# A change to a kernel

A Trainium2 kernel in raw Bass. Each change is traced through the code before it is run; then its result is given, and at the end why.

## The inputs

From the reference program:

~~~python
kernel_name = 'mk_seq_postln_d1_jaxref_r4_48e3b0'
~~~

The reference program's inputs, by name, type and shape:

~~~text
L0_attn_x: float32 [1, 2048, 512]
L0_attn_w_q: float32 [512, 512]
L0_attn_w_k: float32 [512, 512]
L0_attn_w_v: float32 [512, 512]
L0_attn_w_o: float32 [512, 512]
L0_ffn_w_gate: int8 [512, 2048]
L0_ffn_w_up: int8 [512, 2048]
L0_ffn_w_down: int8 [2048, 512]
L0_ffn_s_gate: float32 [2048]
L0_ffn_s_up: float32 [2048]
L0_ffn_s_down: float32 [512]
~~~

## The kernel

This version passes the check below. Parts that the changes do not touch are left out, as marked.

~~~python
from contextlib import ExitStack
import concourse.bass as bass
from concourse import mybir
ALU = mybir.AluOpType
ACT = mybir.ActivationFunctionType
AX_X = mybir.AxisListType.X
F32 = mybir.dt.float32
F32R = mybir.dt.float32r
BF16 = mybir.dt.bfloat16
I8 = mybir.dt.int8
I32 = mybir.dt.int32
P = 128
# ... lines 13 to 15 left out
HD = 32
KC = C // P
HG = P // HD
G = C // P
BLK = 512
NB = T // BLK
TB = BLK // P
QGRP = 128
SCALE = float(HD) ** -0.5
# ... lines 25 to 27 left out
MROW = 3 * HD
# ... lines 29 to 32 left out
def quantize_tile(dve, nc, raw, quant, sign, small, step, base, sign_done, nth, signs):
    nc.vector.tensor_reduce(small[:, 0:4], raw.rearrange("p (g c) -> p g c", c=QGRP), AX_X, ALU.add,
                            apply_absolute_value=True).then_inc(step, 1)
    dve.wait_ge(step, base + 1)
    nc.vector.tensor_scalar(small[:, 4:8], small[:, 0:4], 1.0 / QGRP, W_EPS, ALU.mult, ALU.max).then_inc(step, 1)
    dve.wait_ge(step, base + 2)
    nc.vector.tensor_scalar(small[:, 8:12], small[:, 4:8], 0.5, None, ALU.mult).then_inc(step, 1)
    dve.wait_ge(step, base + 3)
    dve.wait_ge(sign_done, nth)
    for g in range(C // QGRP):
        cols = slice(g * QGRP, (g + 1) * QGRP)
        last = nc.vector.tensor_scalar(quant[:, cols], quant[:, cols], small[:, 8 + g:9 + g], None, ALU.is_gt)
    last.then_inc(step, 1)
    dve.wait_ge(step, base + 4)
    for g in range(C // QGRP):
        cols = slice(g * QGRP, (g + 1) * QGRP)
        last = nc.vector.scalar_tensor_tensor(quant[:, cols], quant[:, cols], small[:, 4 + g:5 + g], sign[:, cols],
                                              ALU.mult, ALU.mult)
    last.then_inc(signs, 1)
def project_program(nc, x, w_qkv, w_o, rope, parts, v_all, wo_hi, wo_lo, ident, spare):
    NT = 3 * G
    NP = 2 * G + TB
    NR = 2 * G
    with ExitStack() as ctx:
        def sb(name, shape, dt):
            return ctx.enter_context(nc.sbuf_tensor("pj_" + name, shape, dt))
        def sem(name):
            return ctx.enter_context(nc.semaphore("pj_" + name))
# ... lines 61 to 70 left out
        turned = sb("turned", [P, 2, BLK], F32)
# ... lines 72 to 74 left out
        ps_t = ctx.enter_context(nc.psum_tensor("pj_ps_t", [P, KC, BLK], F32))
        ps_o = ctx.enter_context(nc.psum_tensor("pj_ps_o", [P, 4, BLK], F32))
        ident_zero, ident_ready, passed = sem("ident_zero"), sem("ident_ready"), sem("passed")
        w_loaded, w_sign, wo_sign = [sem(f"w_loaded{j}") for j in range(4)], sem("w_sign"), sem("wo_sign")
        w_step, w_signs, w_sub, w_ste = sem("w_step"), sem("w_signs"), sem("w_sub"), sem("w_ste")
        w_turned, w_hi_done, w_lo_done = sem("w_turned"), sem("w_hi_done"), sem("w_lo_done")
        wo_loaded, wo_step, wo_signs, wo_sub, wo_ste = (
            sem("wo_loaded"), sem("wo_step"), sem("wo_signs"), sem("wo_sub"), sem("wo_ste"))
        wo_turned, wo_hi_done, wo_lo_done = sem("wo_turned"), sem("wo_hi_done"), sem("wo_lo_done")
        x_loaded, rope_loaded = sem("x_loaded"), sem("rope_loaded")
        x_turned, x_hi_done, x_lo_done = sem("x_turned"), sem("x_hi_done"), sem("x_lo_done")
        prod_ready, prod_copied = sem("prod_ready"), sem("prod_copied")
        turn_done, cos_done, sin_done, rope_done = sem("turn_done"), sem("cos_done"), sem("sin_done"), sem("rope_done")
        split_hi, split_lo, stored = sem("split_hi"), sem("split_lo"), [sem(f"stored{i}") for i in range(4)]
# ... lines 89 to 91 left out
        def tiles(eng, first, then):
            def body(i, last):
                for j in range(4):
                    if not (last and j + LEAD >= 4):
                        first(i * 4 + (j + LEAD), (j + LEAD) % 4)
                    then(i * 4 + j, j)
            for n in range(LEAD):
                first(n, n)
# ... lines 100 to 102 left out
        with nc.Block() as block:
            @block.sync
            def _(sp):
# ... lines 106 to 109 left out
                for s in stored:
                    sp.sem_inc(s, 16)
# ... lines 112 to 120 left out
                def body(b, last):
                    for i in range(NR):
                        if i == 4 and not last:
# ... lines 124 to 127 left out
                    if not last:
# ... lines 129 to 139 left out
            def _(pool):
# ... lines 141 to 147 left out
                pool.sem_inc(w_ste, W4)
                pool.sem_inc(wo_ste, O1)
                pool.sem_inc(split_lo, O4)
                nc.gpsimd.memset(ident[:], 0.0).then_inc(ident_zero, 1)
                pool.wait_ge(ident_zero, 1)
                nc.gpsimd.affine_select(out=ident[:], in_=ident[:], compare_op=ALU.not_equal, fill=1.0, base=0,
# ... lines 154 to 157 left out
                with pool.Fori(0, NB) as b:
# ... lines 159 to 164 left out
                    for i in range(NR):
                        pool.wait_ge(prod_copied, b * NP + (O4 + i + 1))
                        pool.wait_ge(rope_done, b * NR + (i + 1))
                        nc.gpsimd.tensor_tensor(by_cos[:, i % 2, :], proj[:, i % 2, :], rope_t[:, 0, :],
                                                ALU.mult).then_inc(cos_done, 1)
# ... lines 170 to 173 left out
            def _(pe):
                pe.sem_inc(w_turned, W4)
                pe.sem_inc(x_turned, KC4)
                pe.sem_inc(wo_turned, O1)
                pe.wait_ge(ident_ready, 1)
                with pe.Fori(0, NT // 4) as i:
                    for j in range(4):
                        pe.wait_ge(w_ste, i * 4 + (W4 + j + 1))
                        pe.wait_ge(w_lo_done, i * 4 + (j + 1))
                        for k in range(KC):
                            last = nc.tensor.transpose(ps_t[:, j, k * P:(k + 1) * P],
                                                       w_q[:, j, 0, k * P:(k + 1) * P], ident[:])
                        last.then_inc(w_turned, 1)
                pe.wait_ge(w_lo_done, NT + W4)
                with pe.Fori(0, NB) as b:
                    pe.wait_ge(x_loaded, b * 16 + 16)
                    pe.wait_ge(wo_lo_done, b + O1)
                    for k in range(KC):
                        pe.wait_ge(x_lo_done, b * KC + (k + 1))
                        for t in range(TB):
                            last = nc.tensor.transpose(ps_t[:, k, t * P:(t + 1) * P],
                                                       x_nat[:, t, k * P:(k + 1) * P], ident[:])
                        last.then_inc(x_turned, 1)
                    for i in range(NP):
# ... lines 198 to 202 left out
                        for n, (w, m) in enumerate(terms):
                            for k in range(KC):
# ... lines 205 to 207 left out
                                if i < NR:
                                    lhs, rhs = w[:, i, k, :], m[:, k, :]
                                else:
                                    lhs, rhs = w[:, k, (i - NR) * P:(i - NR + 1) * P], m[:, 2 * G:3 * G, k, :]
                                last = nc.tensor.matmul(ps_o[:, i % 4, :], lhs, rhs,
                                                        start=(n == 0 and k == 0), stop=(n == 2 and k == KC - 1))
                        last.then_inc(prod_ready, 1)
                        if i == WO_AT:
                            pe.wait_ge(wo_ste, b + (O1 + 1))
                            for k in range(KC):
                                last = nc.tensor.transpose(ps_t[:, 0, k * P:(k + 1) * P],
                                                           w_q[:, 0, 0, k * P:(k + 1) * P], ident[:])
                            last.then_inc(wo_turned, 1)
            @block.scalar
            def _(act):
                act.sem_inc(prod_copied, O4)
# ... lines 224 to 228 left out
                def high_weights(n, j):
                    act.wait_ge(w_turned, n + (W4 + 1))
                    nc.scalar.activation(wt_hi[:, n, :, :], ps_t[:, j, :].rearrange("p (k c) -> p k c", c=P),
                                         ACT.Copy).then_inc(w_hi_done, 1)
                tiles(act, sign, high_weights)
                with act.Fori(0, NB) as b:
                    for k in range(KC):
                        act.wait_ge(x_turned, b * KC + (KC4 + k + 1))
                        nc.scalar.activation(xt_hi[:, k, :], ps_t[:, k, :], ACT.Copy).then_inc(x_hi_done, 1)
# ... lines 238 to 241 left out
                    def high(i):
                        act.wait_ge(rope_done, b * NR + (R2 + i + 1))
                        act.wait_ge(stored[i % 4], b * (16 * NR // 4) + 16 * (i // 4 + 1))
                        nc.scalar.activation(split[:, i % 4, 0, :], rotated[:, i % 2, :], ACT.Copy).then_inc(split_hi, 1)
                    for i in range(NP):
                        act.wait_ge(prod_ready, b * NP + (i + 1))
                        if i < NR:
                            act.wait_ge(rope_done, b * NR + (i + 1))
                            nc.scalar.activation(proj[:, i % 2, :], ps_o[:, i % 4, :],
                                                 ACT.Copy).then_inc(prod_copied, 1)
                        else:
                            nc.scalar.activation(v_all[:, b * TB + (i - NR), :], ps_o[:, i % 4, :],
                                                 ACT.Copy).then_inc(prod_copied, 1)
                        if 1 <= i <= NR:
                            high(i - 1)
                        if i == WO_AT + 1:
                            act.wait_ge(wo_turned, b + (O1 + 1))
                            nc.scalar.activation(wo_hi[:, b, :, :], ps_t[:, 0, :].rearrange("p (k c) -> p k c", c=P),
                                                 ACT.Copy).then_inc(wo_hi_done, 1)
            @block.vector
            def _(dve):
                dve.sem_inc(w_lo_done, W4)
                dve.sem_inc(wo_lo_done, O1)
                dve.sem_inc(x_lo_done, KC4)
                dve.sem_inc(rope_done, R2)
# ... lines 267 to 275 left out
                swap = [(r + HD // 2) % HD for r in range(HD)]
                with dve.Fori(0, NB) as b:
# ... lines 278 to 285 left out
                    for i in range(NR):
                        dve.wait_ge(prod_copied, b * NP + (O4 + i + 1))
                        dve.sem_inc(passed, 1)
                        nc.vector.stream_shuffle(turned[:, i % 2, :], proj[:, i % 2, :], swap).then_inc(turn_done, 1)
                        dve.wait_ge(turn_done, b * NR + (i + 1))
                        nc.vector.tensor_tensor(turned[:, i % 2, :], turned[:, i % 2, :], rope_t[:, 1, :],
                                                ALU.mult).then_inc(sin_done, 1)
                        dve.wait_ge(sin_done, b * NR + (i + 1))
                        dve.wait_ge(cos_done, b * NR + (i + 1))
                        if i >= 2:
                            dve.wait_ge(split_lo, b * NR + (O4 + i - 1))
                        nc.vector.tensor_tensor(rotated[:, i % 2, :], by_cos[:, i % 2, :], turned[:, i % 2, :],
                                                ALU.add).then_inc(rope_done, 1)
                        if i == WO_AT + 2:
                            dve.wait_ge(wo_hi_done, b + 1)
                            nc.vector.tensor_tensor(wo_lo[:, b, :, :], ps_t[:, 0, :].rearrange("p (k c) -> p k c", c=P),
                                                    wo_hi[:, b, :, :].bitcast(F32), ALU.subtract).then_inc(wo_lo_done, 1)
AU = [16 * (b + 1) for b in range(NB)]
# ... lines 304 to 353 stand in the diff
            return ctx.enter_context(nc.sbuf_tensor("at_" + name, shape, dt))
        def sem(name):
            return ctx.enter_context(nc.semaphore("at_" + name))
# ... lines 357 to 363 stand in the diff
        ones = sb("ones", [P, HD], F32)
        part_max = sb("part_max", [P, 2, TB * HG, NB], F32)
# ... lines 366 to 372 stand in the diff
        ps_y = ctx.enter_context(nc.psum_tensor("at_ps_y", [P, BLK], F32))
        ps_l = ctx.enter_context(nc.psum_tensor("at_ps_l", [P, BLK], F32))
        const_step, consts_ready, ones_rows = sem("const_step"), sem("consts_ready"), sem("ones_rows")
        q_loaded = [sem(f"q_loaded{b}") for b in range(NB)]
        k_loaded = [sem(f"k_loaded{b}") for b in range(NB)]
        v_loaded = [sem(f"v_loaded{b}") for b in range(NB)]
        unit_ready, unit_drained = sem("unit_ready"), sem("unit_drained")
        max_step, max_ready, max_turned, max_placed = (
# ... lines 381 to 388 stand in the diff
        def passes(eng, body):
            with eng.Fori(0, G - 1) as g:
                body(g, False)
            body(G - 1, True)
        def before(m):
            return PH + ORDINAL[m]
        with nc.Block() as block:
            @block.gpsimd
            def _(pool):
                nc.gpsimd.memset(tail[:], 0.0).then_inc(const_step, 1)
                nc.gpsimd.memset(strip[:], 0.0).then_inc(const_step, 1)
                pool.wait_ge(const_step, 2)
                for r in range(2):
                    nc.gpsimd.affine_select(out=tail[:], in_=tail[:], compare_op=ALU.not_equal, fill=1.0,
                                            base=-MROW - r, pattern=[[-2, HG]], channel_multiplier=1).then_inc(const_step, 1)
                    pool.wait_ge(const_step, 3 + r)
                nc.gpsimd.memset(turn_in[:], 0.0).then_inc(consts_ready, 1)
                nc.gpsimd.memset(ones[:], 1.0).then_inc(consts_ready, 1)
                nc.gpsimd.affine_select(out=strip[:], in_=strip[:], compare_op=ALU.is_ge, fill=LOWEST, base=BLK - P,
                                        pattern=[[-1, BLK]], channel_multiplier=1).then_inc(consts_ready, 1)
                def body(g, last):
# ... lines 410 to 422 stand in the diff
            @block.sync
            def _(sp):
                def load(stack, b, w, g, order, done):
                    for r, part in enumerate(order):
                        src = parts[w, g, b].rearrange("(j d) r t -> d j r t", d=HD)[:, :, part, :]
                        sp.dma_start(stack[r * HD:(r + 1) * HD].bitcast(F32), src).then_inc(done, 16)
                def load_q(g, b):
                    load(q_stack[:, b, :, :], b, 0, g, (0, 0, 1), q_loaded[b])
                def load_k(g, b):
                    load(k_stack[:, :, b * BLK:(b + 1) * BLK], b, 1, g, (0, 1, 0), k_loaded[b])
                def load_v(g, b):
                    sp.dma_start(v_grp[:, b * TB:(b + 1) * TB, :],
                                 v_all[:, b * TB:(b + 1) * TB, bass.ds(g * P, P)]).then_inc(v_loaded[b], 16)
                for b in range(NB):
                    load_q(0, b)
                    load_k(0, b)
# ... lines 439 to 454 stand in the diff
                    if len(ring) >= 2:
                        s, per, v = ring[-2]
                        pe.wait_ge(s, g * per + v)
                def unit(g, gq, m, u, drained):
                    j, qt, c = units(m)[u]
                    if u == 0:
                        pe.wait_ge(q_loaded[m], gq * LOADS + LOADS)
                    if u % (TB * HG) == 0:
                        pe.wait_ge(k_loaded[c], gq * LOADS + LOADS)
                    wait_bank(g)
                    w = BLK if c < m else (qt + 1) * P
                    nc.tensor.matmul(ps_m[:, len(ring) % 2, 0:w],
                                     q_stack[0:MROW, m, j, qt * P:(qt + 1) * P],
                                     k_stack[0:MROW, j, c * BLK:c * BLK + w], start=True, stop=True).then_inc(unit_ready, 1)
                    ring.append((unit_drained, NA, drained))
                def turn_maxima(g, m, n):
                    wait_bank(g)
                    pe.wait_ge(max_ready, g * NB + n)
                    for qt in range(TB):
                        last = nc.tensor.transpose(ps_m[:, len(ring) % 2, qt * P:(qt + 1) * P],
                                                   turn_in[:, m % 2, qt, :], ident[:])
                    last.then_inc(max_turned, 1)
                    ring.append((max_placed, NB, n))
                for m in range(PH):
                    for u in range(AU[m]):
                        unit(0, 0, m, u, (m * AU[0]) + u + 1)
                    turn_maxima(0, m, m + 1)
                pe.wait_ge(ones_rows, 2)
                def body(g, last):
                    del ring[:]
                    ring.extend([(unit_drained, NA, U0), (max_placed, NB, PH)])
                    drained = U0
                    for step in pass_order(last):
# ... lines 488 to 495 stand in the diff
                            lo = first_query(t)
                            for j in (2 * pair, 2 * pair + 1):
                                last_mm = nc.tensor.matmul(ps_s[:, j, lo:BLK], k_stack[:, j, i * P:(i + 1) * P],
                                                           q_stack[:, b, j, lo:BLK], start=True, stop=True)
# ... lines 500 to 521 stand in the diff
                            _, m, u = step
                            drained += 1
                            unit(g, g if m >= 2 else g + 1, m, u, drained)
                        elif kind == "turn":
                            turn_maxima(g, step[1], before(step[1]) + 1)
                passes(pe, body)
            @block.scalar
            def _(act):
                def place_maxima(g, m, n, r):
                    act.wait_ge(max_turned, g * NB + n)
# ... lines 532 to 538 stand in the diff
                place_maxima(0, 0, 1, AU[0])
                place_maxima(0, 1, 2, AU[0] + 1 + AU[1])
                def body(g, last):
                    r = 0
                    for step in pass_order(last):
                        if step[0] == "scores":
                            _, t, pair = step
# ... lines 546 to 560 stand in the diff
                            place_maxima(g, step[1], before(step[1]) + 1, r)
                            r += 1
                passes(act, body)
# ... lines 564 to 569 stand in the diff
                dve.wait_ge(consts_ready, 3)
                def drain_unit(g, m, u, r, drained, spilled):
                    j, qt, c = units(m)[u]
                    dve.wait_ge(unit_ready, g * NA + drained)
                    out = part_max[:, m % 2, qt * HG + j, c:c + 1]
                    if c < m:
                        nc.vector.tensor_reduce(out, ps_m[:, r % 2, :], AX_X, ALU.max).then_inc(unit_drained, 1)
                    else:
                        w = (qt + 1) * P
                        if len(spilled) >= 2:
                            dve.wait_ge(unit_drained, g * NA + spilled[-2])
                        dve.sem_inc(passed, 1)
                        nc.vector.tensor_tensor_reduce(spill[:, len(spilled) % 2, 0:w], ps_m[:, r % 2, 0:w],
                                                       strip[:, BLK - w:BLK], 1.0, LOWEST, ALU.add, ALU.max,
                                                       out).then_inc(unit_drained, 1)
                        spilled.append(drained)
                def finish_maxima(g, m, n, drained):
# ... lines 587 to 593 left out
                    to = turn_in[:, buf, :, MROW:MROW + 2 * HG].rearrange("p t (j r) -> p t j r", r=2)
                    hi = neg_max_hi[:, buf, :].bitcast(F32).rearrange("p (t j) -> p t j", j=HG)
                    nc.vector.tensor_copy(to[:, :, :, 0], hi)
                    nc.vector.tensor_tensor(to[:, :, :, 1], neg_max[:, buf, :].rearrange("p (t j) -> p t j", j=HG), hi,
                                            ALU.subtract).then_inc(max_ready, 1)
                spilled, drained = [], 0
                for m in range(PH):
                    for u in range(AU[m]):
                        drained += 1
                        drain_unit(0, m, u, drained - 1 + m, drained, spilled)
                    finish_maxima(0, m, m + 1, drained)
                def body(g, last):
                    r, drained, spilled = 0, U0, []
                    for step in pass_order(last):
                        kind = step[0]
                        if kind == "max":
                            drained += 1
                            drain_unit(g, step[1], step[2], r, drained, spilled)
                            r += 1
                        elif kind == "finish":
# ... lines 614 to 630 stand in the diff
    with ExitStack() as ctx:
        def sb(name, shape, dt):
            return ctx.enter_context(nc.sbuf_tensor("op_" + name, shape, dt))
        def sem(name):
            return ctx.enter_context(nc.semaphore("op_" + name))
        w_i8 = sb("w_i8", [P, 2, INTER // 4], I32)
        y_hi = sb("y_hi", [P, 2, KC, P], F32R)
        y_lo = sb("y_lo", [P, 2, KC, P], F32R)
        x_in = sb("x_in", [P, 2, C], F32)
        res = sb("res", [P, 2, C], F32)
        stats = sb("stats", [P, 2, 6], F32)
        mean_var = sb("mean_var", [P, 2, 2], F32)
        var_eps = sb("var_eps", [P, 2], F32)
        rstd = sb("rstd", [P, 2], F32)
        half = sb("half", [P, 1], F32)
        ps_o = ctx.enter_context(nc.psum_tensor("op_ps_o", [P, 2, C], F32))
        ffn_loaded, ffn_done = [sem("ffn_loaded0"), sem("ffn_loaded1")], sem("ffn_done")
        x_loaded = [sem("xin_loaded0"), sem("xin_loaded1")]
        half_set, passed = sem("half_set"), sem("passed")
        y_hi_done, y_lo_done, out_ready = sem("y_hi_done"), sem("y_lo_done"), sem("out_ready")
        res_done, stats_done, var_done, rstd_done, x1_done = (
            sem("res_done"), sem("stats_done"), sem("var_done"), sem("rstd_done"), sem("x1_done"))
        B2 = 2
        with nc.Block() as block:
            @block.sync
            def _(sp):
# ... lines 657 to 667 left out
            def _(pool):
# ... lines 669 to 675 left out
            def _(pe):
                pe.sem_inc(out_ready, B2)
                with pe.Fori(0, TT // 2) as i:
                    for j in range(2):
                        pe.wait_ge(res_done, i * 2 + (j + 1))
                        pe.wait_ge(y_hi_done, i * 2 + (j + 1))
                        for n, (y, w) in enumerate(((y_hi, wo_hi), (y_hi, wo_lo), (y_lo, wo_hi))):
                            if n == 2:
                                pe.wait_ge(y_lo_done, i * 2 + (j + 1))
                            for k in range(KC):
                                last = nc.tensor.matmul(ps_o[:, j, :], y[:, j, k, :], w[:, :, k, :],
                                                        start=(n == 0 and k == 0), stop=(n == 2 and k == KC - 1))
                        last.then_inc(out_ready, 1)
            @block.scalar
            def _(act):
                act.sem_inc(ffn_done, B2)
                with act.Fori(0, NCH // 2) as i:
                    for j in range(2):
                        act.wait_ge(out_ready, i * 2 + (j + 1))
                        nc.scalar.activation(y_hi[:, j, :, :], y_all[:, :, bass.ds((i * 2 + j) * P, P)],
                                             ACT.Copy).then_inc(y_hi_done, 1)
                        act.wait_ge(ffn_loaded[j], i * 16 + 16)
                        nc.scalar.activation(w_ffn_sb[:, i * 2 + j, :], w_i8[:, j, :].bitcast(I8), ACT.Copy).then_inc(ffn_done, 1)
                for t in range(NCH, TT):
                    act.wait_ge(out_ready, t + 1)
                    nc.scalar.activation(y_hi[:, t % 2, :, :], y_all[:, :, t * P:(t + 1) * P],
                                         ACT.Copy).then_inc(y_hi_done, 1)
            @block.vector
            def _(dve):
                dve.sem_inc(res_done, B2)
                dve.sem_inc(x1_done, B2)
                with dve.Fori(0, TT // 2) as i:
# ... lines 708 to 711 left out
                    for j in range(2):
# ... lines 713 to 720 left out
                        dve.sem_inc(passed, 1)
# ... lines 722 to 725 left out
                    for j in range(2):
                        dve.wait_ge(rstd_done, i * 2 + (j + 1))
                        nc.vector.tensor_scalar(x1_all[:, i * 2 + j, :], res[:, j, :], mean_var[:, j, 0:1], rstd[:, j:j + 1],
                                                ALU.subtract, ALU.mult).then_inc(x1_done, 1)
def ffn_program(nc, scales, s_down, out, x1_all, w_ffn_sb, ident, spare, x1t_hi, x1t_lo):
    with ExitStack() as ctx:
        def sb(name, shape, dt):
            return ctx.enter_context(nc.sbuf_tensor("ff_" + name, shape, dt))
        def sem(name):
            return ctx.enter_context(nc.semaphore("ff_" + name))
# ... lines 736 to 751 left out
        ps_gu = ctx.enter_context(nc.psum_tensor("ff_ps_gu", [P, 2, 2, BLK], F32))
        ps_d = ctx.enter_context(nc.psum_tensor("ff_ps_d", [P, TB, C], F32))
        consts_loaded, half_set, passed = sem("consts_loaded"), sem("half_set2"), sem("passed")
        blk_loaded, x1_turned, x1_hi_done, x1_lo_done = (
            sem("blk_loaded"), sem("x1_turned"), sem("x1_hi_done"), sem("x1_lo_done"))
        gate_ready, up_ready, gate_done, fuse_done, fuse_hi_done, fuse_lo_done, down_done = (
            sem("gate_ready"), sem("up_ready"), sem("gate_done"), sem("fuse_done"), sem("fuse_hi_done"),
            sem("fuse_lo_done"), sem("down_done"))
        z_scaled, z_done, stats_done, var_done, rstd_done, result_done, stored = (
            sem("z_scaled"), sem("z_done"), sem("stats_done2"), sem("var_done2"), sem("rstd_done2"),
            sem("result_done"), [sem(f"stored{t}") for t in range(TB)])
# ... lines 763 to 770 left out
        with nc.Block() as block:
            @block.sync
            def _(sp):
                for t in range(TB):
                    sp.sem_inc(stored[t], 16)
                sp.dma_start(s_gu[:], scales).then_inc(consts_loaded, 16)
                sp.dma_start(s_dn[:], s_down.unsqueeze(0).to_broadcast([P, C])).then_inc(consts_loaded, 16)
# ... lines 778 to 790 left out
            def _(pool):
                pool.sem_inc(fuse_lo_done, B2)
                nc.gpsimd.memset(half[:], -0.5).then_inc(half_set, 1)
                pool.wait_ge(half_set, 1)
                def invert(n):
                    pool.wait_ge(var_done, n)
                    nc.gpsimd.tensor_tensor(rstd[:], var_eps[:], half[:], ALU.pow).then_inc(rstd_done, 1)
                def body(b, first):
                    for o in range(NO):
# ... lines 800 to 803 left out
                        if o == NORM_AT[2] and not first:
                            invert(b)
                blocks(pool, body)
                invert(NB)
            @block.tensor
            def _(pe):
                pe.sem_inc(down_done, B2)
                def down(o, base):
                    pe.wait_ge(fuse_hi_done, base + (o + 1))
                    for n, f in enumerate((fuse_hi, fuse_lo)):
                        if n == 1:
                            pe.wait_ge(fuse_lo_done, base + (B2 + o + 1))
                        for t in range(TB):
                            last = nc.tensor.matmul(ps_d[:, t, :], f[:, o % 2, t * P:(t + 1) * P], w_down[:, o, :],
                                                    start=(o == 0 and n == 0), stop=(o == NO - 1 and n == 1))
                    last.then_inc(down_done, 1)
                def body(b, first):
                    pe.wait_ge(blk_loaded, b * 16 + 16)
                    for k in range(KC):
                        if not first:
                            pe.wait_ge((gate_done, fuse_done)[k // 2], b * NO + (k % 2 + 1))
                        for t in range(TB):
                            last = nc.tensor.transpose(ps_gu[:, k // 2, k % 2, t * P:(t + 1) * P],
                                                       x1_blk[:, t, k * P:(k + 1) * P], ident[:])
                        last.then_inc(x1_turned, 1)
                    if not first:
                        down(NO - 1, b * NO - NO)
                    for o in range(NO):
                        for s, (w, ready, free) in enumerate(((w_gate, gate_ready, gate_done), (w_up, up_ready, fuse_done))):
# ... lines 833 to 835 left out
                            for n, m in enumerate((x1t_hi, x1t_lo)):
                                for k in range(KC):
                                    if o == 0 and s == 0:
                                        pe.wait_ge((x1_hi_done, x1_lo_done)[n], b * KC + (k + 1))
                                    last = nc.tensor.matmul(ps_gu[:, s, o % 2, :], w[:, k, o * P:(o + 1) * P], m[:, k, :],
                                                            start=(n == 0 and k == 0), stop=(n == 1 and k == KC - 1))
                            last.then_inc(ready, 1)
# ... lines 843 to 849 left out
            def _(act):
                act.sem_inc(gate_done, B2)
                act.wait_ge(consts_loaded, 32)
                def body(b, first):
                    for k in range(KC):
                        act.wait_ge(x1_turned, b * KC + (k + 1))
                        nc.scalar.activation(x1t_hi[:, k, :], ps_gu[:, k // 2, k % 2, :], ACT.Copy).then_inc(x1_hi_done, 1)
                    for o in range(NO):
                        act.wait_ge(gate_ready, b * NO + (o + 1))
                        act.wait_ge(fuse_done, b * NO + (o + 1))
                        nc.scalar.activation(gate[:, o % 2, :], ps_gu[:, 0, o % 2, :], ACT.Silu,
                                             scale=s_gu[:, 0, o:o + 1]).then_inc(gate_done, 1)
                        act.wait_ge(fuse_done, b * NO + (B2 + o + 1))
                        act.wait_ge(down_done, b * NO + (o + 1))
                        nc.scalar.activation(fuse_hi[:, o % 2, :], fuse[:, o % 2, :], ACT.Copy).then_inc(fuse_hi_done, 1)
                blocks(act, body)
            @block.vector
            def _(dve):
                dve.sem_inc(z_scaled, TB)
                dve.sem_inc(fuse_done, B2)
                dve.wait_ge(consts_loaded, 32)
                def scale_down(n):
# ... lines 872 to 874 left out
                    for t in range(TB):
                        nc.vector.tensor_tensor(z[:, t, :], ps_d[:, t, :], s_dn[:], ALU.mult).then_inc(z_scaled, 1)
# ... lines 877 to 882 left out
                def aggregate(n):
                    dve.wait_ge(stats_done, n * (2 * TB) + TB)
                    dve.sem_inc(passed, 1)
# ... lines 886 to 889 left out
                def normalise(n, t):
# ... lines 891 to 894 left out
                    nc.vector.tensor_scalar(result[:, t, :], z[:, t, :], mean_var[:, t, 0:1], rstd[:, t:t + 1],
                                            ALU.subtract, ALU.mult).then_inc(result_done, 1)
                def body(b, first):
# ... lines 898 to 901 left out
                    if not first:
                        scale_down(b - 1)
                    for o in range(NO):
# ... lines 905 to 907 left out
                        nc.vector.scalar_tensor_tensor(fuse[:, o % 2, :], ps_gu[:, 1, o % 2, :], s_gu[:, 1, o:o + 1],
                                                       gate[:, o % 2, :], ALU.mult, ALU.mult).then_inc(fuse_done, 1)
                        if not first:
                            for at, step in zip(NORM_AT, (add_residual, statistics, None, normalise)):
                                if at <= o < at + TB and step:
                                    step(b - 1, o - at)
# ... lines 914 to 923 left out
def build(nc, x, w_qkv, w_o, rope, w_ffn, scales, s_down, out):
    xt = x.rearrange("(t p) c -> t p c", p=P)
    with ExitStack() as ctx:
        def sb(name, shape, dt):
            return ctx.enter_context(nc.sbuf_tensor(name, shape, dt))
        ident = sb("ident", [P, P], F32)
        y_all = sb("y_all", [P, G, T], F32)
        parts = nc.dram_tensor("parts", (2, G, NB, P, 2, BLK), F32, kind="Internal").ap()
# ... lines 932 to 942 left out
def kernel(**inputs):
# ... lines 944 to 948 left out
    inv_freq = np.float32(1) / np.power(np.float32(10000), np.arange(HD // 2, dtype=np.float32) / np.float32(HD // 2))
# ... lines 950 to 952 left out
    rope = np.tile(rope, (HG, 1, 1))
# ... lines 954 to 967 left out
    args = {n: nc.dram_tensor(n, a.shape, mybir.dt.from_np(a.dtype), kind="ExternalInput").ap() for n, a in arrays.items()}
    out = nc.dram_tensor("out", (T, C), F32, kind="ExternalOutput").ap()
# ... lines 970 to 972 left out
~~~

## The check

Each version is built for the chip and then run in the instruction-level simulator with its race detector on. The run must end, and the outputs must be finite and agree with the reference within bounds. A version can fail by a data race, a semaphore race, a deadlock, NaN or inf, wrong values, a read of memory that it has not written, or a refusal by the build. The simulator fills memory that was never written with NaN and refuses most reads of bytes that still belong to an earlier tile. The race detector takes semaphore waits and drains, with what follows from them, as order. Queue order serves between TensorE's matmuls and transposes, except in the row-tile case below; on another engine it does not order a compute instruction's write after an earlier compute instruction's read, whatever the distance. It also counts as data races, when nothing orders them, two engines on one PSUM bank and 32-partition quadrant, reads included; two matmuls from different row tiles of one tiling mode into one bank and quadrant; and two Pool instructions in which different Q7 cores both read or both write the same 16 partitions, the cores being counted from each operand's start partition. A wait on an engine's compute instruction covers its earlier compute instructions. Most reads of SBUF or PSUM bytes last written under another tensor's name are refused, padding included.

## Change 1, to the kernel above

~~~diff
--- before.py
+++ after.py
@@ -304,50 +304,110 @@
 KT = [TB * (b + 1) for b in range(NB)]
 NA, NK = sum(AU), sum(KT)
 CUM_K = [sum(KT[:b]) for b in range(NB + 1)]
-SPREAD = [(2, 1.3, 10.8), (3, 11.2, 22.8), (0, 30.5, 34.0), (1, 34.5, 39.4)]
-ORDINAL = {m: n for n, (m, _, _) in enumerate(SPREAD)}
+RING = 4
+LAG = 2
+MAXIMA = (2, 3, 0, 1)
+ORDINAL = {m: n for n, m in enumerate(MAXIMA)}
 def units(b):
     return [(j, qt, c) for c in range(b + 1) for qt in range(TB) for j in range(HG)]
-def block_of(t):
-    b = max(b for b in range(NB) if CUM_K[b] <= t)
-    return b, t - CUM_K[b]
+def block_tiles(b):
+    full, diagonal = KT[b] - TB, TB
+    return sorted(range(KT[b]), key=lambda i: i if i < full else (i - full + 0.5) * full / diagonal - 0.5 if full else i)
+TILES = [(b, i) for b in range(NB) for i in block_tiles(b)]
+DIAGONAL = [i >= KT[b] - TB for b, i in TILES]
+LAST_USE = {c: max(t for t, (b, i) in enumerate(TILES) if i // TB == c) for c in range(NB)}
+FIRST_USE = {c: min(t for t, (b, i) in enumerate(TILES) if i // TB == c) for c in range(NB)}
 def first_query(t):
-    b, i = block_of(t)
+    b, i = TILES[t]
     return max(0, i - (KT[b] - TB)) * P
+def masks_until(t):
+    return 2 * sum(DIAGONAL[:t + 1])
 def pass_order(last):
-    base, marks = [], []
-    for t in range(NK + 1):
+    SIGNAL = 0.2
+    keys = []
+    for t in range(NK + LAG):
         if t < NK:
-            width = 1 - first_query(t) / BLK
-            base += [(("scores", t, 0), t, 0.4 * width), (("scores", t, 1), t, 0.4 * width)]
-        if t:
-            b, i = block_of(t - 1)
-            width = 1 - first_query(t - 1) / BLK
-            base += [(("sums", t - 1), t, width), (("values", t - 1), t, width)]
-            if i == KT[b] - 1:
-                base.append((("copy", b), t, 0))
-    between = []
-    for m, start, end in SPREAD:
-        if last and m < 2:
+            keys += [("scores", t, 0), ("scores", t, 1)]
+        if t >= LAG:
+            keys += [("sums", t - LAG), ("values", t - LAG)]
+            if t - LAG + 1 in CUM_K:
+                keys += [("copy", TILES[t - LAG][0])]
+    maxima = []
+    for m in MAXIMA[:2] if last else MAXIMA:
+        maxima += [("max", m, u) for u in range(AU[m])] + [("turn", m)]
+    order = []
+    pe = act = vector = 0.0
+    bank = [0.0, 0.0]
+    at = {("placed", 0): 0.0, ("placed", 1): 0.0, ("loaded", 2, 0): 0.0, ("loaded", 3, 0): 5.0}
+    later = []
+    while keys or maxima:
+        while later and later[0][0] <= max(vector, pe):
+            vector = max(vector, later[0][0]) + 0.8
+            order.append(later.pop(0)[1])
+        ready = {}
+        if keys:
+            kind, t = keys[0][:2]
+            w = 1 - first_query(t) / BLK if kind != "copy" else 0
+            need = []
+            if kind == "scores":
+                if t:
+                    need.append(at["exp", t - 1, keys[0][2]])
+                if t in CUM_K:
+                    need.append(at.get(("placed", TILES[t][0]), 1e9))
+            elif kind == "sums":
+                need.append(at["exp", t, 1] + (0.6 if DIAGONAL[t] else 0))
+                if t in CUM_K and t:
+                    need.append(at["turned"])
+            ready["keys"] = max([pe] + [n + SIGNAL for n in need])
+        if maxima:
+            step = maxima[0]
+            if step[0] == "turn":
+                need = [at["max_ready"]]
+            else:
+                m, c = step[1], units(step[1])[step[2]][2]
+                need = [at.get(("loaded", m, c if m < 2 else 0), 1e9)]
+            ready["maxima"] = max([pe, bank[0] + SIGNAL] + [n + SIGNAL for n in need])
+        if "maxima" in ready and ready["maxima"] <= ready.get("keys", 1e9):
+            pe = ready["maxima"]
+            maxima.pop(0)
+            order.append(step)
+            if step[0] == "turn":
+                pe += 0.5
+                act = max(act, pe + SIGNAL) + 1.8
+                at["placed", step[1]] = act
+                bank = [bank[1], act]
+            else:
+                m, u = step[1:]
+                j, qt, c = units(m)[u]
+                w = 1 if c < m else (qt + 1) / TB
+                pe += 0.02 + 0.21 * w
+                vector = max(vector, pe + SIGNAL) + (0.62 if c < m else 0.12 + 0.53 * w)
+                bank = [bank[1], vector]
+                if u == AU[m] - 1:
+                    vector += 0.6
+                    at["max_ready"] = vector
+                    order.append(("finish", m))
             continue
-        for u in range(AU[m]):
-            between.append((start + (end - start) * u / (AU[m] - 1), ("max", m, u)))
-        between += [(end + 0.01, ("finish", m)), (end + 0.45, ("turn", m))]
-    for b in range(NB):
-        for k in range(TB):
-            between.append((CUM_K[b + 1] + 0.8 + 0.35 * k, ("invert", b, k)))
-        between.append((CUM_K[b + 1] + 2.3, ("scale", b)))
-    between.sort(key=lambda e: e[0])
-    order, spent, total = [], {}, {}
-    for _, t, w in base:
-        total[t] = total.get(t, 0) + w
-    for step, t, w in base:
-        at = t + spent.get(t, 0) / total[t]
-        while between and between[0][0] <= at:
-            order.append(between.pop(0)[1])
+        pe = ready["keys"]
+        step = keys.pop(0)
         order.append(step)
-        spent[t] = spent.get(t, 0) + w
-    return order + [step for _, step in between]
+        if step[0] == "scores":
+            pe += 0.43 * w
+            act = max(act, pe + SIGNAL) + 0.05 + 0.85 * w
+            at["exp", t, step[2]] = act
+        elif step[0] == "copy":
+            vector = max(vector, pe + SIGNAL) + 0.6
+            act = max(act, pe + SIGNAL) + 0.5
+            at["turned"] = max(vector, act)
+            later += [(vector + 0.7, ("invert", step[1])), (vector + 1.4, ("scale", step[1]))]
+        else:
+            pe += 0.17 + 0.86 * w
+            if step[0] == "values":
+                for c in range(2):
+                    if t == LAST_USE[c]:
+                        at["loaded", c, c] = pe + 5.0
+                        at["loaded", 1 - c, c] = pe + 5.0
+    return order + [step for _, step in later]
 def attention_program(nc, parts, y_all, v_all, ident):
     with ExitStack() as ctx:
         def sb(name, shape, dt):
@@ -357,7 +417,7 @@
         k_stack = sb("k_stack", [P, HG, T], F32R)
         q_stack = sb("q_stack", [P, NB, HG, BLK], F32R)
         v_grp = sb("v_grp", [P, T // P, P], F32)
-        probs = sb("probs", [P, 2, HG, BLK], F32)
+        probs = sb("probs", [P, RING, HG, BLK], F32)
         tail = sb("tail", [P, HG], F32)
         strip = sb("strip", [P, BLK], F32)
         spill = sb("spill", [P, 2, BLK], BF16)
@@ -366,7 +426,9 @@
         neg_max = sb("neg_max", [P, 2, TB * HG], F32)
         neg_max_hi = sb("neg_max_hi", [P, 2, TB * HG], F32R)
         turn_in = sb("turn_in", [P, 2, TB, P], F32)
-        row_sums = sb("row_sums", [P, 2, BLK], F32)
+        sums_t = sb("sums_t", [P, BLK], F32)
+        inv_t = sb("inv_t", [P, BLK // HD], F32)
+        inv_sum = sb("inv_sum", [P, BLK], F32)
         y_raw = sb("y_raw", [P, 2, BLK], F32)
         ps_m = ctx.enter_context(nc.psum_tensor("at_ps_m", [P, 2, BLK], F32))
         ps_s = ctx.enter_context(nc.psum_tensor("at_ps_s", [P, HG, BLK], F32))
@@ -381,8 +443,9 @@
             sem("max_step"), sem("max_ready"), sem("max_turned"), sem("max_placed"))
         scores_ready, exp_done, masked, values_done = (
             sem("scores_ready"), sem("exp_done"), sem("masked"), sem("values_done"))
-        sums_copied, inverted, scaled, passed = sem("sums_copied"), sem("inverted"), sem("scaled"), sem("passed")
-        V2, C1 = 2, 1
+        y_copied, sums_turned, inverted, scaled, passed = (
+            sem("y_copied"), sem("sums_turned"), sem("inverted"), sem("scaled"), sem("passed"))
+        VR, C1 = RING, 1
         LOADS = 16 * 3
         U0 = AU[0] + AU[1]
         PH = 2
@@ -410,13 +473,12 @@
                     for step in pass_order(last):
                         if step[0] == "scores":
                             _, t, pair = step
-                            b, i = block_of(t)
-                            if i < KT[b] - TB:
+                            if not DIAGONAL[t]:
                                 continue
                             pool.wait_ge(exp_done, g * (2 * NK) + (2 * t + pair + 1))
                             pool.sem_inc(passed, 1)
                             lo = first_query(t)
-                            tri = probs[:, t % 2, 2 * pair:2 * pair + 2, lo:lo + P]
+                            tri = probs[:, t % RING, 2 * pair:2 * pair + 2, lo:lo + P]
                             nc.gpsimd.affine_select(out=tri, in_=tri, compare_op=ALU.is_ge, fill=0.0, base=0,
                                                     pattern=[[0, 2], [1, P]], channel_multiplier=-1).then_inc(masked, 1)
                 passes(pool, body)
@@ -439,16 +501,16 @@
                     load_v(0, b)
                 with sp.Fori(0, G - 1) as g:
                     for b in range(NB - 1):
-                        sp.wait_ge(values_done, g * NK + (V2 + CUM_K[b + 1]))
+                        sp.wait_ge(values_done, g * NK + (VR + CUM_K[b + 1]))
                         load_q(g + 1, b)
                     for b in range(NB):
-                        sp.wait_ge(values_done, g * NK + (V2 + CUM_K[NB - 1] + (b + 1) * TB))
+                        sp.wait_ge(values_done, g * NK + (VR + LAST_USE[b] + 1))
                         load_k(g + 1, b)
                         load_v(g + 1, b)
                     load_q(g + 1, NB - 1)
             @block.tensor
             def _(pe):
-                pe.sem_inc(values_done, V2)
+                pe.sem_inc(values_done, VR)
                 pe.wait_ge(consts_ready, 3)
                 ring = []
                 def wait_bank(g):
@@ -488,8 +550,8 @@
                         kind = step[0]
                         if kind == "scores":
                             _, t, pair = step
-                            b, i = block_of(t)
-                            if i == 0 and pair == 0:
+                            b, i = TILES[t]
+                            if t in CUM_K and pair == 0:
                                 pe.wait_ge(max_placed, g * NB + (b + 1))
                             if t >= 1:
                                 pe.wait_ge(exp_done, g * (2 * NK) + (2 * (t - 1) + pair + 1))
@@ -500,22 +562,26 @@
                             last_mm.then_inc(scores_ready, 1)
                         elif kind in ("sums", "values"):
                             t = step[1]
-                            b, i = block_of(t)
+                            b, i = TILES[t]
+                            first, final = t in CUM_K, t + 1 in CUM_K
                             if kind == "sums":
-                                if i == 0:
-                                    pe.wait_ge(sums_copied, g * NB + (C1 + b))
-                                if i >= KT[b] - TB:
-                                    pe.wait_ge(masked, g * (2 * TB * NB) + 2 * (TB * b + i - (KT[b] - TB) + 1))
+                                if first:
+                                    pe.wait_ge(sums_turned, g * NB + (C1 + b))
+                                if DIAGONAL[t]:
+                                    pe.wait_ge(masked, g * (2 * TB * NB) + masks_until(t))
                                 else:
                                     pe.wait_ge(exp_done, g * (2 * NK) + 2 * (t + 1))
-                            elif b == NB - 1 and i % TB == 0 or i == 0:
-                                pe.wait_ge(v_loaded[i // TB], g * 16 + 16)
+                            else:
+                                if first:
+                                    pe.wait_ge(y_copied, g * NB + (C1 + b))
+                                if t == FIRST_USE[i // TB]:
+                                    pe.wait_ge(v_loaded[i // TB], g * 16 + 16)
                             lo = first_query(t)
                             for j in range(HG):
                                 rows = slice(j * HD, (j + 1) * HD)
                                 to, lhs = (ps_l, ones[:, :]) if kind == "sums" else (ps_y, v_grp[:, i, rows])
-                                last_mm = nc.tensor.matmul(to[rows, lo:BLK], lhs, probs[:, t % 2, j, lo:BLK],
-                                                           start=(i == 0), stop=(i == KT[b] - 1))
+                                last_mm = nc.tensor.matmul(to[rows, lo:BLK], lhs, probs[:, t % RING, j, lo:BLK],
+                                                           start=first, stop=final)
                             if kind == "values":
                                 last_mm.then_inc(values_done, 1)
                         elif kind == "max":
@@ -532,7 +598,7 @@
                     nc.scalar.activation(q_stack[MROW:P, m, :, :],
                                          ps_m[MROW:P, r % 2, :].unsqueeze(1).to_broadcast([P - MROW, HG, BLK]),
                                          ACT.Copy).then_inc(max_placed, 1)
-                act.sem_inc(sums_copied, C1)
+                act.sem_inc(y_copied, C1)
                 act.wait_ge(const_step, 4)
                 nc.scalar.activation(k_stack[MROW:P, 2:4, :], tail[MROW:P, 2:4].unsqueeze(2).to_broadcast([P - MROW, 2, T]),
                                      ACT.Copy).then_inc(ones_rows, 1)
@@ -546,15 +612,14 @@
                             lo = first_query(t)
                             act.wait_ge(scores_ready, g * (2 * NK) + (2 * t + pair + 1))
                             act.wait_ge(values_done, g * NK + (t + 1))
-                            nc.scalar.activation(probs[:, t % 2, 2 * pair:2 * pair + 2, lo:BLK],
+                            nc.scalar.activation(probs[:, t % RING, 2 * pair:2 * pair + 2, lo:BLK],
                                                  ps_s[:, 2 * pair:2 * pair + 2, lo:BLK], ACT.Exp,
                                                  scale=SCALE).then_inc(exp_done, 1)
                         elif step[0] == "copy":
                             b = step[1]
-                            act.wait_ge(values_done, g * NK + (V2 + CUM_K[b + 1]))
+                            act.wait_ge(values_done, g * NK + (VR + CUM_K[b + 1]))
                             act.wait_ge(scaled, g * NB + (b + 1))
-                            nc.scalar.activation(row_sums[:, b % 2, :], ps_l[:], ACT.Copy)
-                            nc.scalar.activation(y_raw[:, b % 2, :], ps_y[:], ACT.Copy).then_inc(sums_copied, 1)
+                            nc.scalar.activation(y_raw[:, b % 2, :], ps_y[:], ACT.Copy).then_inc(y_copied, 1)
                         elif step[0] == "max":
                             r += 1
                         elif step[0] == "turn":
@@ -564,6 +629,7 @@
             @block.vector
             def _(dve):
                 dve.sem_inc(scaled, 2)
+                dve.sem_inc(sums_turned, C1)
                 dve.wait_ge(const_step, 4)
                 nc.vector.tensor_copy(k_stack[MROW:P, 0:2, :],
                                       tail[MROW:P, 0:2].unsqueeze(2).to_broadcast([P - MROW, 2, T])).then_inc(ones_rows, 1)
@@ -614,17 +680,23 @@
                             finish_maxima(g, step[1], before(step[1]) + 1, drained)
                         elif kind == "turn":
                             r += 1
+                        elif kind == "copy":
+                            dve.wait_ge(values_done, g * NK + (VR + CUM_K[step[1] + 1]))
+                            nc.vector.transpose(sums_t[:], ps_l[:]).then_inc(sums_turned, 1)
                         elif kind == "invert":
-                            _, b, k = step
-                            cols = slice(k * P, (k + 1) * P)
-                            if k == 0:
-                                dve.wait_ge(sums_copied, g * NB + (C1 + b + 1))
-                            nc.vector.reciprocal(row_sums[:, b % 2, cols], row_sums[:, b % 2, cols]).then_inc(inverted, 1)
+                            b = step[1]
+                            dve.wait_ge(sums_turned, g * NB + (C1 + b + 1))
+                            nc.vector.reciprocal(inv_t[:], sums_t[:].rearrange("p (k c) -> p k c", c=HD)[:, :, 0]
+                                                 ).then_inc(inverted, 1)
+                            dve.wait_ge(inverted, g * (2 * NB) + (2 * b + 1))
+                            nc.vector.transpose(inv_sum[:], inv_t[:].unsqueeze(2).to_broadcast([P, BLK // HD, HD])
+                                                ).then_inc(inverted, 1)
                         elif kind == "scale":
                             b = step[1]
-                            dve.wait_ge(inverted, g * (NB * TB) + (b + 1) * TB)
+                            dve.wait_ge(y_copied, g * NB + (C1 + b + 1))
+                            dve.wait_ge(inverted, g * (2 * NB) + 2 * (b + 1))
                             nc.vector.tensor_tensor(y_all[:, g, b * BLK:(b + 1) * BLK], y_raw[:, b % 2, :],
-                                                    row_sums[:, b % 2, :], ALU.mult).then_inc(scaled, 1)
+                                                    inv_sum[:], ALU.mult).then_inc(scaled, 1)
                 passes(dve, body)
 def output_program(nc, x, wo_hi, wo_lo, w_ffn, y_all, x1_all, w_ffn_sb):
     TT = T // P
~~~

### Trace

1. Diff in order.
 - Schedule tables: `SPREAD` gives way to `MAXIMA`, `RING = 4` and `LAG = 2`; `block_tiles`/`TILES` reorder tiles inside a block; `DIAGONAL`, `LAST_USE`, `FIRST_USE` and `masks_until` are new. `pass_order` becomes a greedy simulation.
 - SBUF: `probs` gets 4 slots; `row_sums` becomes `sums_t`, `inv_t`, `inv_sum`.
 - Semaphores: `sums_copied` splits into `y_copied` (ACT) and `sums_turned` (DVE); V2 becomes VR = 4.
 - Pool masks use slot `t % RING`. SP waits use `LAST_USE`. PE waits, `start` and `stop` follow `TILES`.
 - ACT copies only `ps_y`. DVE transposes `ps_l`, inverts 16 columns, transposes back and scales.

2. Sizes. `ps_t` and `ps_o` fill 8 banks with KC = 4, so C = 512 and G = 4. `MAXIMA` implies NB = 4, T = 2048. Then KT = 4, 8, 12, 16; NK = 40; CUM_K = 0, 4, 12, 24, 40; NA = 160.

3. Tile order. Block 0 runs 0,1,2,3. Block 1 keys are 4→0, 5→1, and so on; the sort is stable, giving 0,4,1,5,2,6,3,7. Block 2: 0,8,1,2,9,3,4,10,5,6,11,7. Block 3: 0,1,12,2,3,4,13,5,6,7,14,8,9,10,15,11. Does `start=first` ever meet a narrow tile? The first is always i = 0 with lo = 0, so all 512 columns of every quadrant are cleared and written. Later diagonals add only from `lo`. The Trainium skill gives the clear per bank and quadrant, and each head j owns one quadrant, so heads do not clear each other.

4. Does `pass_order` end with a legal order? Maxima 2 and 3 start from `at` entries 0.0 and 5.0. Scores 12 and 24 need `placed` 2 and 3, 1e9 until the turn, so those maxima go first. Maxima 0 and 1 need `loaded`, set after values at `LAST_USE`: c = 0 at t = 28, c = 1 at t = 33. Both `(0,0)`, `(1,0)` and `(1,1)` are set. `at["turned"]` exists before sums 4 because copy 0 directly follows values 3. Both lists drain; `later` is flushed during the pass or returned at the end.

5. Probability ring. ACT waits `values_done >= g*NK + (t + 1)`; with 4 preset, that is values up to t-4. At t = 4, values 0 are done, and PE sums 0 had waited for `masked`. Slot 0 is therefore clear of Pool, PE and ACT. At step t, values t-4 stand two trips earlier in the order, so no cycle arises. At t = 39 the slot is 3, after values 35.

6. Masks. Pool increments twice per diagonal tile in score order. For t = 5 (tile 4 of block 1) `masks_until` is 2*5 = 10: four tiles of block 0 plus this one. The pass total is 32 = 2*TB*NB, matching the base. Full tiles wait `exp_done` 2(t+1). Before t = 0 of the next pass, sums 39 (tile 11, full) has waited for all 80 exps, so `ps_s` is free even without a wait at t = 0.

7. Reloads. LAST_USE = 28, 33, 39, 38 for c = 0..3. `load_k`/`load_v` wait VR+29, 34, 40, 39. Score matmuls of a tile precede its values on PE, and max units for m = 3 precede score 24, so the reads of `k_stack` are finished. `load_q(g+1, 3)` comes after the wait for 40. Units of the next pass for m = 0 stand after values 28 in the order, so waiting on `k_loaded[0]` cannot block the release of its own load. FIRST_USE = 0, 5, 13, 26: `v_loaded` is awaited once per pass for each c, before any use.

8. Bank ring `ps_m`. Order stays 2, 3, 0, 1 with each turn after its own units; ORDINAL is unchanged. Steps per pass are 160 + 4 = 164, even, so `r` restarting at 0 agrees with PE's preset ring of length 2. `finish` follows the last unit and precedes the turn.

9. `ps_l` and `ps_y`. Copy b on DVE and ACT waits `values_done` VR + CUM_K[b+1], hence all earlier PE work. Sums of block b+1 wait `sums_turned` C1+b+1; values wait `y_copied` likewise. With the preset 1, block 0 of pass g needs 4g copies. The two readers use different banks. ACT's `scaled >= 4g+b+1`, with 2 preset, frees `y_raw[b%2]` from block b-2.

10. DVE buffers without doubling: are writes ordered after earlier reads?
 - `sums_t`: reciprocal b is waited for by `inverted` 2b+1 before the second transpose, so before copy b+1.
 - `inv_t` and `inv_sum`: invert b+1 waits `sums_turned` for its own copy b+1, which follows scale b on DVE; that wait covers scale b's read. This needs scale b before copy b+1: its time is about 1.4 after the copy, and the next copy is at least eight tiles later. Across passes, the remainder is returned before the next pass begins.

11. Values. Rows of a quadrant in `ps_l` are equal because `ones` has 32 columns. A 32x32 block transpose gives `sums_t[32j+c, 32k+r] = l[j, 32k+c]`. Column 0 of each block yields 16 reciprocals; broadcasting over 32 and transposing gives `inv_sum[32j+r, 32k+c] = 1/l`, the wanted layout.

12. Legality. The Trainium skill gives VectorE transposes as 32x32 blocks; 128 and 512 divide. PSUM is read as a single input, output goes to SBUF. It does not say which dtypes the transpose takes. The second input is `[P,16,32]` with step 0 against `[P,512]`; how the builder compares the shapes is not shown. The code also puts `sem_inc(passed, 1)` between a register-valued wait and `stream_shuffle`, `tensor_tensor_reduce` and the looped `affine_select`, while the new transposes directly follow such waits. Whether transposes need that is not shown; it remains the residual risk.

13. Space. Attention tensors: k, q, probs 98304; v_grp 8192; tail 16; strip and spill 4096; ones, part_max and two neg_max 896; turn_in 4096; sums_t, inv_t, inv_sum 4160; y_raw 4096: 123856 bytes. ident 512, y_all 32768, v_all 32768, wo_hi and wo_lo 16384 add to 206288, against about 208 KiB usable. The lines of some long-lived allocations are left out, and no overflow is shown.

14. Weighing. No printed line yields a race, cycle or wrong value. The riskiest new access is the single `inv_sum` rewritten by block b+1, closed by `dve.wait_ge(sums_turned, g * NB + (C1 + b + 1))`. A build refusal of the new transposes is the main remaining doubt. The forecast is a pass.

Verdict before the run: it passes the check (chance of passing: 63 in 100).

### Result

The version passed the check.

## Why change 1 passed

A near version failed with a data race:

~~~text
RaceCondition: Single-core race (core 0)
READ(at_sums_t) without proper synchronization with prior op WRITE(at_sums_t) which is DVE instruction #1323, but this READ is only synchronized with DVE instructions through #1322.
Prior Instruction I-6566 : DVE StreamTranspose wait:S[at_values_done]>=164 out=[dt.float32@at_sums_t_set:[[512, 128], [1, 512]]] in=[dt.float32@at_ps_l_set:[[512, 128], [1, 512]]]  update:S[at_sums_turned]++1
Current Instruction I-6568 : DVE Reciprocal wait:S[at_sums_turned]>=16 out=[dt.float32@at_inv_t_set:[[16, 128], [1, 16]]] in=[dt.float32@at_sums_t_set:[[512, 128], [32, 16]]]  update:S[at_inverted]++1
~~~

From that version to this one:

~~~diff
--- before.py
+++ after.py
@@ -342,4 +342,7 @@
     later = []
     while keys or maxima:
+        while later and later[0][0] <= max(vector, pe):
+            vector = max(vector, later[0][0]) + 0.8
+            order.append(later.pop(0)[1])
         ready = {}
         if keys:
@@ -376,7 +379,4 @@
             else:
                 m, u = step[1:]
-                while later and later[0][0] <= vector:
-                    vector += 0.8
-                    order.insert(-1, later.pop(0)[1])
                 j, qt, c = units(m)[u]
                 w = 1 if c < m else (qt + 1) / TB
~~~

The fragile point is `sums_t`, a single buffer where `row_sums` had two halves. It stays right only if `("invert", b)` stands before `("copy", b + 1)` in `pass_order`. `inv_sum` is single too, but it needs only scale b before invert b+1, which the first-in, first-out `later` gives: the transpose that rewrites it waits on `inverted` for reciprocal b+1, which then follows scale b on DVE.

The line that ensures this is `while later and later[0][0] <= max(vector, pe):` at the head of the loop. `pe` grows with every scores, sums and values step, and the next copy is at least eight tiles away, so both entries are due in time. The deciding rule comes from the code and the message: `sums_turned` counts transposes, so it orders a reader after copy b only.

The near version flushed `later` only in the branch for a max step. In the last pass only maxima 2 and 3 remain, and turn 3 precedes scores 24. Copy 2 follows values 23, after scores 25. No max step is left, so invert 2 waited until after copy 3.

The message fits: `at_values_done>=164` is 3*40 + 4 + 40, copy 3 of g = 3; `at_sums_turned>=16` is 12 + 1 + 2 + 1, the wait of invert 2. That wait reaches the transpose of block 2, while the bytes had been rewritten by block 3's. Block 2 would also have used block 3's sums (values not run).

On a chip. No chip run of this version is shown, and a pass in the simulator leaves that open.

The trace in hindsight. The forecast was right. Step 10 decided it: it asked for scale b before copy b+1, which puts invert b there too, and checked the due times against an eight-tile gap. For `inv_sum` that is more than the code needs, because the `inverted` wait before the second transpose already covers scale b's read; the order is needed for `sums_t`. It quoted no flush line, though, and step 14 credited the `sums_turned` wait, which the near version also had and which did not save `sums_t`; that wait covers the earlier reads only with the order in place. The result settles step 12: the builder took both transposes and the `[P,16,32]` broadcast, and they ran without the `passed` increment. Step 13 rested on left-out allocations; the build found room.

To carry over. When a double buffer becomes single and the issue order comes from a Python scheduling model, check that each deferred reader is emitted before the next writer in every pass, above all the last one, where the steps that trigger the flush may be gone; a counting wait on the earlier write does not order the read against the later write.
